# A change to a kernel

A Trainium2 kernel in raw Bass. Each change is traced through the code before it is run; then its result is given, and at the end why.

## The kernel

This version passes the check below. Parts that the changes do not touch are left out, as marked.

~~~python
import concourse.bass as bass
from concourse import mybir
from contextlib import ExitStack
def moe_block(nc, x, w_qkv, w_out, decay_param, router_w, router_b, gate_w, up_w, down_w,
              shared_gate_w, shared_up_w, shared_down_w, w_late, out):
    f32, f16, i32, u32 = mybir.dt.float32, mybir.dt.float16, mybir.dt.int32, mybir.dt.uint32
    ALU = mybir.AluOpType
    ACT = mybir.ActivationFunctionType
    AX = mybir.AxisListType
    P = 128
    NB, S, H = x.shape
    T = NB * S
    NT = T // P
    TS = S // P
    HC = H // P
    HEADS = decay_param.shape[0]
    D = H // HEADS
    E, I, _ = gate_w.shape
    K = 4
    LN_EPS = 1e-5
    DEN_EPS = 1e-6
    IC = I - P
    GU = 2 * I
    GUW = HC * 2 * GU
    DNW = 4 * H
    EW = GUW + DNW
    NE = E + 1
    PREP = 3
    EARLY = PREP * NB
    ROUTED = T * K // P + E
    TILES = NT + ROUTED
    ROUND = 4
    DEEP = 16
    XG = 7
    BATCH = 8
    CAP = T + P
    ROW = 2 * H + 32
    ID_AT, SHARE_AT, EXP_AT = 2 * H, 2 * H + 8, 2 * H + 16
    SCALE = 1.8
    xv = x.rearrange("b (j p) h -> b p j h", p=P)
    ctx = ExitStack()
    with ctx:
        def sb(name, shape, dt):
            return ctx.enter_context(nc.sbuf_tensor(name, shape, dt))
        def ps(name, shape, dt=f32):
            return ctx.enter_context(nc.psum_tensor(name, shape, dt))
        def sem(name):
            return ctx.enter_context(nc.semaphore(name))
        ACCS = 3
        xrow = nc.dram_tensor("xrow_scratch", [T, ROW // 2], f32, kind="Internal").ap()
        xlist = nc.dram_tensor("xlist_scratch", [E * CAP + P, ROW // 2], f32, kind="Internal").ap()
        acc = [nc.dram_tensor(f"acc{n}_scratch", [T + P, H], f32, kind="Internal").ap() for n in range(ACCS)]
# ... lines 53 to 58 left out
        W = sb("W", [P, NE * EW], f16)
        LATE = (NE - EARLY) * EW // 2
        late = W[:, EARLY * EW:NE * EW].bitcast(f32)
        ARENA = 8448
        arena = sb("arena", [P, ARENA], f32)[:, :]
        def carver(region, size):
            at = [0]
            def carve(words):
                a = at[0]
                at[0] += words
                assert at[0] <= size, (at[0], size)
                return region[:, a:at[0]]
            return carve
        carve = carver(late, LATE)
# ... lines 73 to 87 left out
        carve = carver(arena, ARENA)
# ... lines 89 to 96 left out
        LW = GUW // 2 + DNW // 2
        carve = carver(arena, ARENA)
        STAGES = 2
# ... lines 100 to 102 left out
        row_i = carve(ROUTED)[0:1].bitcast(i32)
        pad_i = carve(E)[0:1].bitcast(i32)
        counts, tiles, tile_end = carve(E), carve(E), carve(E)
        ended = [carve(E) for _ in range(2)]
        pad_row = carve(ROW // 2)
        matched, share, token = carve(DEEP * K), carve(DEEP), carve(DEEP).bitcast(i32)
        STAGED = PREP * (3 * H + HC * (I + IC))
        carve = carver(arena[:, STAGED:], ARENA - STAGED)
        xg_words = [carve(ROW // 2) for _ in range(XG)]
        xg = [words.bitcast(f16) for words in xg_words]
        xT = [carve(H).bitcast(f16).rearrange("p (s c t) -> p s c t", s=2, c=HC) for _ in range(2)]
        gate = [carve(I) for _ in range(2)]
        act32 = [carve(I) for _ in range(2)]
        aT_hi = [carve(P // 2).bitcast(f16) for _ in range(2)]
        aT_lo = [carve(P // 2).bitcast(f16) for _ in range(2)]
        aT_tail = [carve(P // 2).bitcast(f16) for _ in range(2)]
        y_sb = [carve(H) for _ in range(ROUND)]
        sums = [[W[:, 2 * H * TS * (ACCS * b + n):2 * H * TS * (ACCS * b + n + 1)].bitcast(f32).rearrange("p (j h) -> p j h", j=TS)
                 for n in range(ACCS)] for b in range(NB)]
        ident32 = sb("ident32", [P, P], f32)
# ... lines 123 to 133 left out
        row = sb("row", [P, 2], f32)
        before = sb("before", [P, P], f16)
# ... lines 136 to 139 left out
        owner = sb("owner", [P, 2], f32)
        first = sb("first", [P, 2], f32)
        first_row = sb("first_row", [P, 2], f32)
# ... lines 143 to 148 left out
        LISTS = 4
# ... lines 150 to 171 left out
        psD = ps("psD", [P, 2, S])
# ... lines 173 to 181 left out
        x1_stored = sem("x1_stored")
        xrow_stored = sem("xrow_stored")
# ... lines 184 to 192 left out
        xn_ready = sem("xn_ready")
# ... lines 194 to 211 left out
        logits_ready = sem("logits_ready")
# ... lines 213 to 227 left out
        counts_ready, pads_ready, pads_listed = sem("counts_ready"), sem("pads_ready"), sem("pads_listed")
        owner_done, owner_turned, tables_done = sem("owner_done"), sem("owner_turned"), sem("tables_done")
# ... lines 230 to 237 left out
        y_ready, y_done = sem("y_ready"), sem("y_done")
# ... lines 239 to 241 left out
        def shared_tile(t):
            return 0 <= t < NT
        def routed_tile(t):
            return NT <= t < TILES
        def a_tile(t):
            return 0 <= t < TILES
        def listed(j):
            return rows_listed[j % LISTS], 16 * K * (j // LISTS + 1)
        def tiles_listed(b):
            return range(3 * (b - 3), 3 * (b - 2)) if 3 <= b < NB else range(3 * (NB - 3), 3 * (NB - 3) + 5) if b == NB else range(0)
        IN_WINDOW = tiles_listed(NB)[-1] + 1
        def y_sent(t):
            if shared_tile(t):
                return y_kept[t % ROUND], 16 * (t // ROUND + 1)
            return y_stored[t % ROUND], 16 * ((t - NT) // ROUND + 1)
        class Step:
            def __init__(self, b):
                self.b = b
                self.past, self.before, self.now, self.after = 2 <= b, 1 <= b <= NB, b < NB, b < NB - 1
        def steps(do):
            for b in range(NB + 1):
                do(Step(b))
        def wait_apart(eng, semaphore, value):
            eng.wait_ge(semaphore, value)
            nc.vector.memset(carrier[:, :], 0.0)
        SLOTS = [("prep", n) for n in range(3)] + [("xn", c) for c in range(HC)] + [("prep", n) for n in range(3, 6)] \
            + [("xn2", j) for j in range(TS)] + [("prep", n) for n in range(6, 9)]
        assert len(SLOTS) == 15
        ORDER = [("rank", 0)] + SLOTS
        def bank_at(kind, n):
            return 2 if kind == "rank" else SLOTS.index((kind, n)) % 3
        def bank_of(kind, n):
            return psT[bank_at(kind, n)]
        def evacuated(kind, n, b):
            if kind == "rank":
                return picks_ranked, b - 1
            if kind == "prep":
                return prep_lo, 9 * b + n + 1
            if kind == "xn2":
                return xT2_ready, TS * (b - 1) + n + 1
            return xnT_ready, HC * (b + 1) + n + 1
        def there(kind, st):
            return {"rank": st.past, "prep": st.now, "xn2": st.before, "xn": st.after}[kind]
        def wait_bank(eng, kind, n, st):
            at = ORDER.index((kind, n))
            for b in range(st.b, -1, -1):
                for other in reversed(ORDER[:at] if b == st.b else ORDER):
                    if there(other[0], Step(b)) and bank_at(*other) == bank_at(kind, n):
                        eng.wait_ge(*evacuated(*other, b))
                        return
            if bank_at(kind, n) < HC:
                eng.wait_ge(*evacuated("xn", bank_at(kind, n), -1))
# ... lines 294 to 311 left out
        def staged(b):
            return 16 * (4 + 2 * PREP) * (b + 1) + 16 * 4
        LATE_N = NE - EARLY
        def late_tile(t):
            return (t - 2) // 3 if 2 <= t < 2 + 3 * LATE_N and (t - 2) % 3 == 0 else None
        WS = 256.0
        @block.sync
        def _(sp):
            row_at = [[sp.alloc_register(f"row_at{half}_{n}") for n in range(BATCH)] for half in range(2)]
            pad_at = [sp.alloc_register(f"pad_at{n}") for n in range(BATCH)]
            row_of = [0] * TILES
            def rows_of(batch):
                sp.load(row_at[batch % 2], row_i[0:1, BATCH * batch:BATCH * (batch + 1)])
                for n, r in enumerate(row_at[batch % 2]):
                    row_of[NT + BATCH * batch + n] = sp.snap(r, min_val=0, max_val=E * CAP)
            def load_late(n):
                if n >= STAGES:
                    sp.wait_ge(late_lo, n - STAGES + 1)
                sp.dma_start(stage[n % STAGES], w_late[n]).then_inc(late_loaded[n % STAGES], 16)
            def load_tile(t):
                c = t % XG
                if t >= XG:
                    sp.wait_ge(x_turned, t - XG + 1)
                    if routed_tile(t - XG):
                        sp.wait_ge(share_picked, t - XG - NT + 1)
                if shared_tile(t):
                    sp.dma_start(xg_words[c][:, 0:H], xrow_tiles[t][:, 0:H]).then_inc(xg_loaded[c], 16)
                else:
                    if t == NT:
                        for j in range(NT - LISTS, NT):
                            sp.wait_ge(*listed(j))
                        sp.wait_ge(pads_listed, 16 * (E + 1))
                    if (t - NT) % BATCH == 0:
                        rows_of((t - NT) // BATCH)
                    sp.dma_start(xg_words[c], xlist[bass.ds(row_of[t], P)]).then_inc(xg_loaded[c], 16)
# ... lines 347 to 354 left out
            def store_payload(b):
                sp.wait_ge(ids_made, b + 1)
                sp.wait_ge(share_done, b + 1)
                sp.dma_start(xrow_v[b][:, :, H:ROW // 2], payload).then_inc(pay_stored, 16)
            def load_list(j):
                if j >= LISTS:
                    sp.wait_ge(*listed(j - LISTS))
                sp.wait_ge(xrow_stored, 16 * (j // TS + 1))
                sp.wait_ge(pay_stored, 16 * (j // TS + 1))
                sp.dma_start(list_row[j % LISTS][:, :], xrow_tiles[j]).then_inc(list_loaded[j % LISTS], 16)
            def step(st):
                b = st.b
                if b == 3:
                    load_list(0)
                if b >= 3:
                    load_list(tiles_listed(b)[1])
                if st.past:
                    store_payload(b - 2)
                if st.before:
                    sp.wait_ge(x1_done, 2 * b)
                    sp.dma_start(x1_v[b - 1], x1_sb).then_inc(x1_stored, 16)
                    sp.wait_ge(split_done, 2 * b)
                    sp.dma_start(xrow_v[b - 1][:, :, 0:H], row_words).then_inc(xrow_stored, 16)
                if st.now:
                    if not st.before:
                        sp.wait_ge(setup_mm, 1)
                    sp.dma_start(x1_sb, xv[b]).then_inc(residual_loaded, 16)
                if b >= 3:
                    for j in tiles_listed(b)[2:]:
                        load_list(j)
                    load_list(tiles_listed(b)[-1] + 1)
                if st.after:
# ... lines 387 to 390 left out
                        sp.dma_start(acc[n][T:T + P], x[0, 0:P]).then_inc(dump_stored, 16)
            steps(step)
            sp.wait_ge(prep_transposed, 9 * NB)
            for n in range(STAGES):
                load_late(n)
            sp.wait_ge(x1_stored, 16 * NB)
            sp.wait_ge(xrow_stored, 16 * NB)
            sp.wait_ge(logits_ready, TS * NB)
            AHEAD = XG - 1
            for t in range(AHEAD):
                load_tile(t)
            for t in range(TILES + ROUND):
                if t + AHEAD < TILES:
                    load_tile(t + AHEAD)
                if t == 1:
                    store_payload(NB - 1)
                if t % 5 in (0, 2):
                    j = IN_WINDOW + 1 + t // 5 * 2 + (t % 5) // 2
                    if j < NT:
                        load_list(j)
                if shared_tile(t - 3):
                    sp.wait_ge(y_done, t - 2)
                    sp.dma_start(acc1_tiles[t - 3], y_sb[(t - 3) % ROUND]).then_inc(y_kept[(t - 3) % ROUND], 16)
                if t % 4 == 3 and t // 4 < E // BATCH:
                    if t // 4 == 0:
                        sp.wait_ge(pads_ready, 2)
                        sp.dma_start(xlist[E * CAP:E * CAP + P], pad_row).then_inc(pads_listed, 16)
                    sp.load(pad_at, pad_i[0:1, BATCH * (t // 4):BATCH * (t // 4 + 1)])
                    for r in pad_at:
                        sp.dma_start(xlist[bass.ds(sp.snap(r, min_val=0, max_val=E * CAP), P)], pad_row).then_inc(pads_listed, 16)
                n = late_tile(t - 1)
                if n is not None and n + STAGES < LATE_N:
                    load_late(n + STAGES)
            for c in range(ROUND):
                sp.wait_ge(*y_sent(TILES - ROUND + c))
            for b in range(NB):
                for n in range(ACCS):
# ... lines 428 to 432 left out
        def w_halves(e, part):
            off = 2 * part * GU if part < HC else GUW
            width = GU if part < HC else 2 * H
            return W[:, e * EW + off:e * EW + off + width], W[:, e * EW + off + width:e * EW + off + 2 * width], width
        def late_gu(n):
            at = (EARLY + n) * EW
            both = W[:, at:at + GUW].rearrange("p (h s n) -> p h s n", h=HC, s=2)
            return both[:, :, 0], both[:, :, 1]
        def late_dn(n):
            at = (EARLY + n) * EW + GUW
            return W[:, at:at + DNW // 2], W[:, at + DNW // 2:at + DNW]
        @block.gpsimd
        def _(pool):
# ... lines 446 to 471 left out
            def k_sum_product(b, c):
                pool.wait_ge(qphi_done, HC * b + c + 1)
                pool.wait_ge(ksum_done, HC * b + c + 1)
                nc.gpsimd.tensor_tensor(qks[c], qphi[c], ksum[c], ALU.mult).then_inc(qks_done, 1)
            def kv_sum_product(b, c):
                pool.wait_ge(kvsum_done, HC * b + c + 1)
                nc.gpsimd.tensor_tensor(kvsum[c], qphi[c], kvsum[c], ALU.mult).then_inc(qkv_done, 1)
            def root(n, b):
                pool.wait_ge(ln_aggr[n], TS * b + TS)
                nc.gpsimd.tensor_tensor(vare[n][:, :], mv[n][:, :, 1], eps[:, :], ALU.add).then_inc(ln_vare[n], 1)
                pool.wait_ge(ln_vare[n], b + 1)
                nc.gpsimd.tensor_tensor(rstd[n][:, :], vare[n][:, :], mhalf[:, :], ALU.pow).then_inc(ln_rstd[n], 1)
            def list_rows(j, which=range(K)):
                for k in which:
                    if k == 0:
                        pool.wait_ge(list_loaded[j % LISTS], 16 * (j // LISTS + 1))
                        pool.wait_ge(dest_done, j // TS + 1)
                    n = K * j + k
                    nc.gpsimd.indirect_dma_start(xlist[:, :], bass.IndirectOffsetOnAxis(ap=dest[:, n:n + 1], axis=0),
                                                 list_row[j % LISTS][:, :], None).then_inc(rows_listed[j % LISTS], 16)
            def number_rows(b):
                if b >= 1:
                    pool.wait_ge(pay_stored, 16 * b)
                nc.gpsimd.iota(ids, [[P, TS], [0, 1]], base=P * TS * b, channel_multiplier=1).then_inc(ids_made, 1)
            def step(st):
                b = st.b
                if b == NB:
                    pool.wait_ge(prep_transposed, 9 * NB)
                    nc.gpsimd.memset(pad_row, 0.0).then_inc(setup_pool, 1)
                    pool.wait_ge(setup_pool, 6)
                    nc.gpsimd.iota(pad_row[:, ID_AT // 2:ID_AT // 2 + 1].bitcast(i32), [[0, 1]], base=T, channel_multiplier=1).then_inc(pads_ready, 1)
                def list_some(a, z):
                    for n in range(a, min(z, K * len(tiles_listed(b)))):
                        list_rows(tiles_listed(b)[n // K], [n % K])
                if st.past:
                    number_rows(b - 2)
                list_some(0, 2)
                if st.after:
                    root(0, b + 1)
                list_some(2, 5)
                if st.now:
                    k_sum_product(b, 0)
                list_some(5, 7)
                if st.before:
                    root(1, b - 1)
                if st.now:
                    kv_sum_product(b, 0)
                if st.before:
                    for h in range(2):
                        part = slice(2 * h, 2 * h + 2)
                        pool.wait_ge(hi_done, 2 * (b - 1) + h + 1)
                        nc.gpsimd.tensor_tensor(rows[:, part, H:2 * H], xn2[:, part], rows[:, part, 0:H], ALU.subtract).then_inc(split_done, 1)
                list_some(7, 10)
                if st.now:
                    k_sum_product(b, 1)
                list_some(10, 12)
                if st.now:
                    kv_sum_product(b, 1)
                list_some(12, 20)
            root(0, 0)
            steps(step)
            number_rows(NB - 1)
            for j in range(IN_WINDOW, NT):
                list_rows(j)
            pool.wait_ge(x1_stored, 16 * NB)
            pool.wait_ge(dump_stored, 16 * 2)
            pool.wait_ge(zeros_stored, 16 * (NB + 1))
# ... lines 539 to 548 left out
        def _(act):
            act.dma_start(decay_in[:, :], decay_param.rearrange("(h o) -> h o", o=1)).then_inc(consts_loaded, 16)
            act.dma_start(rb_row, router_b.rearrange("(o e) -> o e", o=1)).then_inc(consts_loaded, 16)
            act.dma_start(rw_nat, router_w).then_inc(consts_loaded, 16)
            act.dma_start(wout_sb, w_out.rearrange("(c p) n -> p c n", p=P)).then_inc(wattn_loaded, 16)
            act.wait_ge(setup_mm, 1)
            nc.scalar.activation(decay[:, :], psK[:, 0:HC], ACT.Exp, scale=-1.0).then_inc(setup_act, 1)
            nc.scalar.activation(blockones, psQ[:, 0:P], ACT.Copy).then_inc(setup_act, 1)
            nc.scalar.activation(rb[:, :], psV[:, 0:E], ACT.Copy).then_inc(setup_act, 1)
            nc.scalar.activation(rwT[:, :, 0, :], psD[:, 0, 0:HC * E].rearrange("p (c e) -> p c e", c=HC), ACT.Copy).then_inc(setup_act, 1)
            def act_tile(t):
                if a_tile(t):
                    act.wait_ge(gu_ready, t + 1)
                    nc.scalar.activation(gate[t % 2], psG[t % 2][:, 0:I], ACT.Silu, scale=1 / WS).then_inc(silu_done, 1)
                if a_tile(t - 1):
                    u = (t - 1) % 2
                    act.wait_ge(a_turned, t)
                    nc.scalar.activation(aT_hi[u], psA[u][:, 0:P], ACT.Copy).then_inc(aT_hi_done, 1)
                    nc.scalar.activation(aT_tail[u][0:IC], psA[u][0:IC, P:2 * P], ACT.Copy).then_inc(aT_hi_done, 1)
                if a_tile(t - 2):
                    act.wait_ge(y_ready, t - 1)
                    if t - 2 >= ROUND:
                        act.wait_ge(*y_sent(t - 2 - ROUND))
                    if routed_tile(t - 2):
                        act.wait_ge(share_picked, t - 2 - NT + 1)
                        nc.scalar.activation(y_sb[(t - 2) % ROUND], psY[t % 2], ACT.Copy, scale=share[:, (t - 2 - NT) % DEEP:(t - 2 - NT) % DEEP + 1]).then_inc(y_done, 1)
                    else:
                        nc.scalar.activation(y_sb[(t - 2) % ROUND], psY[t % 2], ACT.Copy, scale=1 / WS).then_inc(y_done, 1)
                if t == 0:
                    share_out(NB - 1)
                n = late_tile(t)
                if n is not None:
                    act.wait_ge(late_loaded[n % STAGES], 16 * (n // STAGES + 1))
                    if n == 0:
                        act.wait_ge(proj_ready, 2 * NB)
                        act.wait_ge(attn_done, HC * NB)
                    hi, _ = late_gu(n)
                    nc.scalar.activation(hi, stage[n % STAGES][:, 0:GUW // 2].rearrange("p (h n) -> p h n", h=HC), ACT.Copy, scale=WS).then_inc(late_hi, 1)
                    hi, _ = late_dn(n)
                    nc.scalar.activation(hi, stage[n % STAGES][:, GUW // 2:LW], ACT.Copy, scale=WS).then_inc(late_hi, 1)
            def share_out(b):
                act.wait_ge(share_shifted, b + 1)
                nc.scalar.activation(shares, shares, ACT.Exp).then_inc(share_exp, 1)
            def xn_out(b):
                for c in range(HC):
                    act.wait_ge(xn_transposed, HC * b + c + 1)
                    nc.scalar.activation(xnT[:, c, :], bank_of("xn", c)[:, :], ACT.Copy).then_inc(xnT_ready, 1)
            def prep_out(b, n):
                act.wait_ge(prep_transposed, 9 * b + n + 1)
                dst, _, width = w_halves(PREP * b + n // 3, n % 3)
                nc.scalar.activation(dst, bank_of("prep", n)[:, 0:width], ACT.Copy, scale=WS).then_inc(prep_hi, 1)
            def k_parts(b, c):
                act.wait_ge(k_ready, HC * b + c + 1)
                nc.scalar.activation(kv[c], psK[:, :], ACT.Exp)
                nc.scalar.activation(kphi[c], psK[:, :], ACT.Relu).then_inc(k_acted, 1)
            def q_parts(b, c):
                act.wait_ge(q_ready, HC * b + c + 1)
                nc.scalar.activation(qks[c], psQ[:, :], ACT.Exp)
                nc.scalar.activation(qphi[c], psQ[:, :], ACT.Relu).then_inc(q_acted, 1)
# ... lines 608 to 655 left out
        def _(dve):
            def norm_stats(n, src, b):
                for j in range(TS):
                    nc.vector.bn_stats(stats[n][:, j], src[:, j]).then_inc(ln_stats[n], 1)
                wait_apart(dve, ln_stats[n], TS * b + TS)
                for j in range(TS):
                    nc.vector.bn_aggr(mv[n][:, j], stats[n][:, j]).then_inc(ln_aggr[n], 1)
# ... lines 663 to 672 left out
            def norm(n, dst, src, b, done):
                dve.wait_ge(ln_rstd[n], b + 1)
                for j in range(TS):
                    nc.vector.tensor_scalar(dst[:, j], src[:, j], mv[n][:, j, 0:1], rstd[n][:, j:j + 1],
                                            ALU.subtract, ALU.mult).then_inc(done, 1)
            def phi(b, c):
                n = HC * b + c
                dve.wait_ge(k_acted, n + 1)
                nc.vector.scalar_tensor_tensor(kphi[c], kv[c], 1.0, kphi[c], ALU.min, ALU.add).then_inc(kphi_done, 1)
                dve.wait_ge(q_acted, n + 1)
                nc.vector.scalar_tensor_tensor(qphi[c], qks[c], 1.0, qphi[c], ALU.min, ALU.add).then_inc(qphi_done, 1)
                dve.wait_ge(kphi_done, n + 1)
                nc.vector.tensor_tensor_scan(ksum[c], decay[:, c:c + 1].to_broadcast([P, S]), kphi[c], 0.0, ALU.mult, ALU.add).then_inc(ksum_done, 1)
            def k_times_v(b, c):
                dve.wait_ge(v_ready, HC * b + c + 1)
                if not (isinstance(b, int) and b == 0):
                    dve.wait_ge(attn_done, HC * b)
                nc.vector.tensor_tensor(kv[c], psV[:, :], kphi[c], ALU.mult).then_inc(kv_done, 1)
            def kv_sum(b, c):
                dve.wait_ge(kv_done, HC * b + c + 1)
                nc.vector.tensor_tensor_scan(kvsum[c], decay[:, c:c + 1].to_broadcast([P, S]), kv[c], 0.0, ALU.mult, ALU.add).then_inc(kvsum_done, 1)
            def prep_out(b, n):
                dve.wait_ge(prep_hi, 9 * b + n + 1)
                hi, dst, width = w_halves(PREP * b + n // 3, n % 3)
                nc.vector.scalar_tensor_tensor(dst, bank_of("prep", n)[:, 0:width], WS, hi, ALU.mult, ALU.subtract).then_inc(prep_lo, 1)
            def step(st):
                b = st.b
                if st.before:
                    dve.wait_ge(den_ready, b)
                    nc.vector.tensor_scalar(rden[:, :], psD[:, 0, 0:TS * HEADS], DEN_EPS, None, ALU.max).then_inc(den_clipped, 1)
                    dve.wait_ge(den_clipped, b)
                    nc.vector.reciprocal(rden[:, :], rden[:, :]).then_inc(den_inverted, 1)
                if st.after:
                    dve.wait_ge(x_loaded[(b + 1) % 2], 16 * ((b + 1) // 2 + 1))
                    norm_stats(0, x_sb[(b + 1) % 2], b + 1)
                if st.past:
                    choose(b - 2)
                if st.before:
                    for c in range(HC):
                        if c == 0:
                            dve.wait_ge(rden_turned, b)
                            dve.wait_ge(qkv_done, HC * b)
                        nc.vector.tensor_tensor(attnT[:, c, :], kvsum[c], psD[:, c, :], ALU.mult).then_inc(attn_done, 1)
                if st.now:
                    phi(b, 0)
# ... lines 718 to 760 left out
            def link(instruction):
                links[0] += 1
                instruction.then_inc(chain, 1)
                dve.wait_ge(chain, links[0])
            def choose(b):
                v = nc.vector
                if b >= 1:
                    dve.wait_ge(pay_stored, 16 * b)
                v.tensor_tensor(shares, top8[:, :, 0:K], top8[:, :, 0:1].to_broadcast([P, TS, K]), ALU.subtract).then_inc(share_shifted, 1)
                dve.wait_ge(topi_done, TS * (b + 1))
                v.tensor_copy(row_experts, idx8[:, :, 0:K]).then_inc(exps_done, 1)
                dve.wait_ge(exps_done, b + 1)
                v.tensor_tensor(picks_v, iota_e[:, :].unsqueeze(1).unsqueeze(1).to_broadcast([P, TS, K, E]),
                                row_experts.unsqueeze(3).to_broadcast([P, TS, K, E]), ALU.is_equal).then_inc(picks_made, 1)
                dve.wait_ge(picks_made, b + 1)
                with nc.allow_low_precision(reason="whole numbers up to 4"):
                    v.tensor_reduce(taken[:, :, :], picks_v.rearrange("p j k e -> p j e k"), AX.X, ALU.add).then_inc(taken_done, 1)
                    dve.wait_ge(taken_done, b + 1)
                    link(v.tensor_reduce(taken_sum[:, :], taken[:, :, :].rearrange("p j e -> p e j"), AX.X, ALU.add))
                v.tensor_tensor(seen[(b + 1) % 2][:, :], seen[b % 2][:, :], taken_sum[:, :], ALU.add).then_inc(seen_done, 1)
            picks_v = picks[:, :].rearrange("p (j k e) -> p j k e", j=TS, k=K)
            ranked = picks[:, :].bitcast(mybir.dt.int16)
            ranked_v = ranked.rearrange("p (j k e) -> p j k e", j=TS, k=K)
            def place(b):
                v = nc.vector
                dve.wait_ge(rank_ready, b + 1)
                v.tensor_tensor(ranked_v, picks_v, bank_of("rank", 0)[:, 0:TS * E].rearrange("p (j e) -> p j e", j=TS).unsqueeze(2).to_broadcast([P, TS, K, E]),
                                ALU.mult).then_inc(picks_ranked, 1)
                dve.wait_ge(picks_ranked, b + 1)
                v.tensor_reduce(rank[:, :], ranked.rearrange("p (n e) -> p n e", e=E), AX.X, ALU.add).then_inc(rank_done, 1)
                dve.wait_ge(rank_done, b + 1)
                v.scalar_tensor_tensor(dest[:, TS * K * b:TS * K * (b + 1)].rearrange("p (j k) -> p j k", k=K), row_experts, float(CAP), rank[:, :].rearrange("p (j k) -> p j k", k=K),
                                       ALU.mult, ALU.add).then_inc(dest_done, 1)
                dve.wait_ge(share_exp, b + 1)
                link(v.tensor_reduce(share_sum[:, :], shares, AX.X, ALU.add))
                link(v.reciprocal(share_sum[:, :], share_sum[:, :]))
                v.scalar_tensor_tensor(shares, shares, SCALE / WS, share_sum[:, :].unsqueeze(2).to_broadcast([P, TS, K]),
                                       ALU.mult, ALU.mult).then_inc(share_done, 1)
            def tables():
                v = nc.vector
                dve.wait_ge(counts_ready, 1)
                link(v.tensor_copy(counts[:, :], psD[:, 0, 0:E]))
                v.scalar_tensor_tensor(pad_i[:, :], iota_e[0:1, :], float(CAP), counts[0:1, :], ALU.mult, ALU.add).then_inc(pads_ready, 1)
                link(v.tensor_scalar(tiles_i[:, :], counts[:, :], float(P - 1), None, ALU.add))
                link(v.tensor_scalar(tiles_i[:, :], tiles_i[:, :], P.bit_length() - 1, None, ALU.arith_shift_right))
                link(v.tensor_copy(tiles[:, :], tiles_i[:, :]))
                link(v.tensor_tensor_scan(tile_end[:, :], one[:, :].to_broadcast([P, E]), tiles[:, :], 0.0, ALU.mult, ALU.add))
                for n in range(2):
                    link(v.tensor_scalar(ended[n][:, :], tile_end[:, :], row[:, n:n + 1], None, ALU.is_le, ALU.add, accum_out=owner[:, n:n + 1]))
                    link(v.tensor_tensor(ended[n][:, :], ended[n][:, :], tiles[:, :], ALU.mult))
                    link(v.tensor_reduce(first[:, n:n + 1], ended[n][:, :], AX.X, ALU.add))
                link(v.tensor_tensor(first[:, :], row[:, :], first[:, :], ALU.subtract))
                link(v.scalar_tensor_tensor(first[:, :], owner[:, :], float(E), first[:, :], ALU.is_lt, ALU.mult))
                link(v.tensor_scalar(first_row[:, :], owner[:, :], float(CAP), None, ALU.mult))
                v.scalar_tensor_tensor(first_row[:, :], first[:, :], float(P), first_row[:, :], ALU.mult, ALU.add).then_inc(owner_done, 1)
            def tables_out():
                v = nc.vector
                dve.wait_ge(owner_turned, 1)
                link(v.tensor_copy(owner_all[:, :], psD[:, 0, 0:ROUTED]))
                v.tensor_scalar(owner_i[:, :], owner_all[0:1, :], float(E - 1), float(EW), ALU.min, ALU.mult).then_inc(tables_done, 1)
                v.tensor_copy(row_i[:, :], psD[0:1, 1, 0:ROUTED]).then_inc(tables_done, 1)
            def turn_out(t):
                dve.wait_ge(x_turned, t + 1)
                nc.vector.tensor_copy(xT[t % 2].rearrange("p s c t -> p (s c t)"), psX[t % 2]).then_inc(xT_done, 1)
                if routed_tile(t):
                    if t - NT >= DEEP:
                        dve.wait_ge(y_done, t - DEEP + 1)
                        dve.wait_ge(*y_sent(t - DEEP))
                    n = (t - NT) % DEEP
                    came = xg[t % XG]
                    nc.vector.tensor_copy(token[:, n:n + 1], came[:, ID_AT:ID_AT + 2].bitcast(i32)).then_inc(token_copied, 1)
                    nc.vector.scalar_tensor_tensor(matched[:, n * K:(n + 1) * K], came[:, EXP_AT:EXP_AT + 2 * K].bitcast(f32), owner_all[:, t - NT:t - NT + 1],
                                                   came[:, SHARE_AT:SHARE_AT + 2 * K].bitcast(f32), ALU.is_equal, ALU.mult,
                                                   accum_out=share[:, n:n + 1]).then_inc(share_picked, 1)
            def dve_tile(t):
                if t == 0:
                    turn_out(0)
                    choose(NB - 1)
                if a_tile(t + 1):
                    turn_out(t + 1)
                if a_tile(t):
                    dve.wait_ge(silu_done, t + 1)
                    nc.vector.scalar_tensor_tensor(act32[t % 2], psG[t % 2][:, I:GU], 1 / WS, gate[t % 2], ALU.mult, ALU.mult).then_inc(a_done, 1)
                if a_tile(t - 1):
                    u = (t - 1) % 2
                    dve.wait_ge(aT_hi_done, 2 * t)
                    nc.vector.tensor_tensor(aT_lo[u], psA[u][:, 0:P], aT_hi[u], ALU.subtract)
                    nc.vector.tensor_tensor(aT_tail[u][IC:P], psA[u][0:IC, P:2 * P], aT_tail[u][0:IC], ALU.subtract).then_inc(aT_lo_done, 1)
                if t == 0:
                    place(NB - 1)
                    tables()
                if t == 1:
                    tables_out()
                n = late_tile(t)
                if n is not None:
                    dve.wait_ge(late_hi, 2 * n + 2)
                    hi, lo = late_gu(n)
                    nc.vector.scalar_tensor_tensor(lo, stage[n % STAGES][:, 0:GUW // 2].rearrange("p (h n) -> p h n", h=HC), WS, hi, ALU.mult, ALU.subtract)
                    hi, lo = late_dn(n)
                    nc.vector.scalar_tensor_tensor(lo, stage[n % STAGES][:, GUW // 2:LW], WS, hi, ALU.mult, ALU.subtract).then_inc(late_lo, 1)
            norm(0, xn, x_sb[0], 0, xn_ready)
            dve.wait_ge(route_made, 7)
# ... lines 863 to 871 left out
        def _(pe):
# ... lines 873 to 881 left out
            def xn_in(b):
                pe.wait_ge(xn_ready, TS * b + TS)
                for c in range(HC):
                    for j in range(TS):
                        last = nc.tensor.transpose(bank_of("xn", c)[:, j * P:(j + 1) * P], xn[:, j, c * P:(c + 1) * P], ident32[:, :])
                    last.then_inc(xn_transposed, 1)
# ... lines 888 to 901 left out
            def rank_rows(b):
                pe.wait_ge(taken_done, b + 1)
                wait_bank(pe, "rank", 0, Step(b + 2))
                out_all = bank_of("rank", 0)[:, 0:TS * E]
                nc.tensor.matmul(out_all, before[:, :], taken[:, :, :].rearrange("p j e -> p (j e)"), start=True, stop=False)
                for j in range(1, TS):
                    nc.tensor.matmul(out_all[:, j * E:TS * E], ones16, taken[:, 0:TS - j, :].rearrange("p j e -> p (j e)"), start=False, stop=False)
                if b == 0:
                    pe.wait_ge(route_made, 7)
                else:
                    pe.wait_ge(seen_done, b)
                nc.tensor.matmul(out_all, ones16, seen[b % 2][:, :].unsqueeze(1).to_broadcast([P, TS, E]), start=False, stop=True).then_inc(rank_ready, 1)
            def count():
                pe.wait_ge(seen_done, NB)
                pe.wait_ge(logits_done, NB + 1)
                nc.tensor.matmul(psD[:, 0, 0:E], ones16, seen[NB % 2][:, :], start=True, stop=True).then_inc(counts_ready, 1)
            def turn_owners():
                pe.wait_ge(owner_done, 1)
                for n in range(2):
                    width = min(P, ROUTED - n * P)
                    nc.tensor.matmul(psD[:, 0, n * P:n * P + width], owner[:, n:n + 1].to_broadcast([P, P]), ident32[:, 0:width], start=True, stop=True)
                    last = nc.tensor.transpose(psD[0:1, 1, n * P:(n + 1) * P], first_row[:, n:n + 1], ident32[:, :])
                last.then_inc(owner_turned, 1)
            def turn_in(t):
                pe.wait_ge(xg_loaded[t % XG], 16 * (t // XG + 1))
                for n in range(2 * HC):
                    last = nc.tensor.transpose(psX[t % 2][:, n * P:(n + 1) * P], xg[t % XG][:, n * P:(n + 1) * P], ident16[:, :])
                last.then_inc(x_turned, 1)
            expert_at = [[pe.alloc_register(f"expert_at{half}_{n}") for n in range(BATCH)] for half in range(2)]
            at_of = [0] * TILES
            def experts_of(batch):
                pe.load(expert_at[batch % 2], owner_i[0:1, BATCH * batch:BATCH * (batch + 1)])
                for n, r in enumerate(expert_at[batch % 2]):
                    at_of[NT + BATCH * batch + n] = pe.snap(r, min_val=0, max_val=(E - 1) * EW)
            def weights(t, off, width, height=P):
                if shared_tile(t):
                    return W[0:height, off:off + width]
                return W[0:height, bass.ds(at_of[t] + (EW + off), width)]
            def pe_tile(t):
# ... lines 941 to 962 left out
                if a_tile(t - 1):
                    u = (t - 1) % 2
                    pe.wait_ge(a_done, t)
                    nc.tensor.transpose(psA[u][:, 0:P], act32[u][:, 0:P], ident32[:, :])
                    nc.tensor.transpose(psA[u][0:IC, P:2 * P], act32[u][:, P:I], ident32[:, :]).then_inc(a_turned, 1)
                if t == 2:
                    turn_owners()
                    pe.wait_ge(tables_done, 2)
                if a_tile(t - 2):
                    u = t % 2
# ... lines 973 to 977 left out
            def project(dst, st, c, which, acted, ready):
                n = HC * st.b + c
                if not (isinstance(n, int) and n == 0):
                    pe.wait_ge(acted, n)
                for h in range(HC):
                    last = nc.tensor.matmul(dst[:, :], wqkv_sb[:, h, which * H + c * P:which * H + (c + 1) * P], xnT[:, h, :],
                                            start=(h == 0), stop=(h == HC - 1))
                last.then_inc(ready, 1)
# ... lines 986 to 1043 left out
            def route(b, j):
                pe.wait_ge(xT2_ready, TS * (b - 1) + j + 1)
                if j == 0:
                    pe.wait_ge(x1_done, 2 * b)
                n = 0
                for sx, sw in ((0, 0), (0, 1), (1, 0)):
                    for c in range(HC):
                        last = nc.tensor.matmul(psD[:, 0, j * E:(j + 1) * E], xT2[j % 2][:, sx, c, :], rwT[:, c, sw, :],
                                                start=(n == 0), stop=(n == 3 * HC - 1))
                        n += 1
                last.then_inc(logits_ready, 1)
            def den(b):
                pe.wait_ge(qks_done, HC * b)
                pe.wait_ge(logits_done, b)
                for c in range(HC):
                    for j in range(TS):
                        n = j * HEADS + c * P // D
                        last = nc.tensor.matmul(psD[:, 0, n:n + P // D], qks[c][:, j * P:(j + 1) * P], head_sums, start=True, stop=True)
                last.then_inc(den_ready, 1)
# ... lines 1063 to 1069 left out
_INS = ['L0_attn_x', 'L0_attn_w_qkv', 'L0_attn_w_out', 'L0_attn_decay_param', 'L0_ffn_router_w', 'L0_ffn_router_b',
        'L0_ffn_gate_w', 'L0_ffn_up_w', 'L0_ffn_down_w', 'L0_ffn_shared_gate_w', 'L0_ffn_shared_up_w', 'L0_ffn_shared_down_w']
_OUTS = [((8, 512, 256), 'float32')]
def laid_out(gate, up, down):
    import numpy as _np
    n, i, h = gate.shape
    gu = _np.concatenate([gate, up], axis=1).reshape(n, 2 * i, h // 128, 128).transpose(0, 3, 2, 1).reshape(n, 128, -1)
    turned = down.transpose(0, 2, 1)
    return _np.concatenate([gu, turned[:, :128], _np.concatenate([turned[:, 128:], turned[:, 128:]], axis=1)], axis=2)
def kernel(**inputs):
# ... lines 1080 to 1087 left out
    for name in _INS + ['w_late']:
        a = _np.ascontiguousarray(given[name])
        arrays[f"in_{name}_dram"] = a
        args.append(nc.dram_tensor(f"in_{name}_dram", a.shape, _mybir.dt.from_np(a.dtype), kind="ExternalInput").ap())
    for i, (shape, dtype) in enumerate(_OUTS):
        dt = _mybir.dt.from_np(_np.dtype(dtype))
        args.append(nc.dram_tensor(f"out_{i}_dram", shape, dt, kind="ExternalOutput").ap())
# ... lines 1095 to 1099 left out
~~~

## The check

Each version is built for the chip and then run in the instruction-level simulator with its race detector on. The run must end, and the outputs must be finite and agree with the reference within bounds. A version can fail by a data race, a semaphore race, a deadlock, NaN or inf, wrong values, a read of memory that it has not written, or a refusal by the build. The simulator fills memory that was never written with NaN and refuses most reads of bytes that still belong to an earlier tile.

## Change 1, to the kernel above

~~~diff
--- before.py
+++ after.py
@@ -108,6 +108,7 @@
         matched, share, token = carve(DEEP * K), carve(DEEP), carve(DEEP).bitcast(i32)
         STAGED = PREP * (3 * H + HC * (I + IC))
         carve = carver(arena[:, STAGED:], ARENA - STAGED)
+        y_sb = [carve(H) for _ in range(ROUND)]
         xg_words = [carve(ROW // 2) for _ in range(XG)]
         xg = [words.bitcast(f16) for words in xg_words]
         xT = [carve(H).bitcast(f16).rearrange("p (s c t) -> p s c t", s=2, c=HC) for _ in range(2)]
@@ -116,7 +117,6 @@
         aT_hi = [carve(P // 2).bitcast(f16) for _ in range(2)]
         aT_lo = [carve(P // 2).bitcast(f16) for _ in range(2)]
         aT_tail = [carve(P // 2).bitcast(f16) for _ in range(2)]
-        y_sb = [carve(H) for _ in range(ROUND)]
         sums = [[W[:, 2 * H * TS * (ACCS * b + n):2 * H * TS * (ACCS * b + n + 1)].bitcast(f32).rearrange("p (j h) -> p j h", j=TS)
                  for n in range(ACCS)] for b in range(NB)]
         ident32 = sb("ident32", [P, P], f32)
@@ -313,12 +313,12 @@
             return 16 * (4 + 2 * PREP) * (b + 1) + 16 * 4
         LATE_N = NE - EARLY
         def late_tile(t):
-            return (t - 2) // 3 if 2 <= t < 2 + 3 * LATE_N and (t - 2) % 3 == 0 else None
+            return (t - 5) // 3 if 5 <= t < 5 + 3 * LATE_N and (t - 5) % 3 == 0 else None
         WS = 256.0
         @block.sync
         def _(sp):
             row_at = [[sp.alloc_register(f"row_at{half}_{n}") for n in range(BATCH)] for half in range(2)]
-            pad_at = [sp.alloc_register(f"pad_at{n}") for n in range(BATCH)]
+            pad_at = [sp.alloc_register(f"pad_at{n}") for n in range(4)]
             row_of = [0] * TILES
             def rows_of(batch):
                 sp.load(row_at[batch % 2], row_i[0:1, BATCH * batch:BATCH * (batch + 1)])
@@ -356,6 +356,7 @@
                 sp.wait_ge(ids_made, b + 1)
                 sp.wait_ge(share_done, b + 1)
                 sp.dma_start(xrow_v[b][:, :, H:ROW // 2], payload).then_inc(pay_stored, 16)
+            FIRST = XG
             def load_list(j):
                 if j >= LISTS:
                     sp.wait_ge(*listed(j - LISTS))
@@ -367,7 +368,12 @@
                 if b == 3:
                     load_list(0)
                 if b >= 3:
-                    load_list(tiles_listed(b)[1])
+                    for j in tiles_listed(b)[1:3]:
+                        load_list(j)
+                if b == NB:
+                    sp.wait_ge(xn_ready, TS * NB)
+                    for t in range(FIRST):
+                        load_tile(t)
                 if st.past:
                     store_payload(b - 2)
                 if st.before:
@@ -380,7 +386,7 @@
                         sp.wait_ge(setup_mm, 1)
                     sp.dma_start(x1_sb, xv[b]).then_inc(residual_loaded, 16)
                 if b >= 3:
-                    for j in tiles_listed(b)[2:]:
+                    for j in tiles_listed(b)[3:]:
                         load_list(j)
                     load_list(tiles_listed(b)[-1] + 1)
                 if st.after:
@@ -391,31 +397,26 @@
                         sp.dma_start(acc[n][T:T + P], x[0, 0:P]).then_inc(dump_stored, 16)
             steps(step)
             sp.wait_ge(prep_transposed, 9 * NB)
-            for n in range(STAGES):
-                load_late(n)
-            sp.wait_ge(x1_stored, 16 * NB)
-            sp.wait_ge(xrow_stored, 16 * NB)
-            sp.wait_ge(logits_ready, TS * NB)
             AHEAD = XG - 1
-            for t in range(AHEAD):
-                load_tile(t)
             for t in range(TILES + ROUND):
-                if t + AHEAD < TILES:
+                if AHEAD <= t + AHEAD < TILES and t + AHEAD >= FIRST:
                     load_tile(t + AHEAD)
-                if t == 1:
+                if t < STAGES:
+                    load_late(t)
+                if t == 3:
                     store_payload(NB - 1)
-                if t % 5 in (0, 2):
-                    j = IN_WINDOW + 1 + t // 5 * 2 + (t % 5) // 2
+                if t % 5 in (2, 4):
+                    j = IN_WINDOW + 1 + t // 5 * 2 + (t % 5) // 4
                     if j < NT:
                         load_list(j)
                 if shared_tile(t - 3):
                     sp.wait_ge(y_done, t - 2)
                     sp.dma_start(acc1_tiles[t - 3], y_sb[(t - 3) % ROUND]).then_inc(y_kept[(t - 3) % ROUND], 16)
-                if t % 4 == 3 and t // 4 < E // BATCH:
-                    if t // 4 == 0:
-                        sp.wait_ge(pads_ready, 2)
-                        sp.dma_start(xlist[E * CAP:E * CAP + P], pad_row).then_inc(pads_listed, 16)
-                    sp.load(pad_at, pad_i[0:1, BATCH * (t // 4):BATCH * (t // 4 + 1)])
+                if t == 8:
+                    sp.wait_ge(pads_ready, 2)
+                    sp.dma_start(xlist[E * CAP:E * CAP + P], pad_row).then_inc(pads_listed, 16)
+                if 8 <= t < 8 + E // 4:
+                    sp.load(pad_at, pad_i[0:1, 4 * (t - 8):4 * (t - 7)])
                     for r in pad_at:
                         sp.dma_start(xlist[bass.ds(sp.snap(r, min_val=0, max_val=E * CAP), P)], pad_row).then_inc(pads_listed, 16)
                 n = late_tile(t - 1)
@@ -505,27 +506,26 @@
                         list_rows(tiles_listed(b)[n // K], [n % K])
                 if st.past:
                     number_rows(b - 2)
-                list_some(0, 2)
+                list_some(0, 3)
                 if st.after:
                     root(0, b + 1)
-                list_some(2, 5)
+                list_some(3, 6)
                 if st.now:
                     k_sum_product(b, 0)
-                list_some(5, 7)
+                list_some(6, 8)
                 if st.before:
                     root(1, b - 1)
                 if st.now:
                     kv_sum_product(b, 0)
+                list_some(8, 9)
                 if st.before:
                     for h in range(2):
                         part = slice(2 * h, 2 * h + 2)
                         pool.wait_ge(hi_done, 2 * (b - 1) + h + 1)
                         nc.gpsimd.tensor_tensor(rows[:, part, H:2 * H], xn2[:, part], rows[:, part, 0:H], ALU.subtract).then_inc(split_done, 1)
-                list_some(7, 10)
+                list_some(9, 12)
                 if st.now:
                     k_sum_product(b, 1)
-                list_some(10, 12)
-                if st.now:
                     kv_sum_product(b, 1)
                 list_some(12, 20)
             root(0, 0)
@@ -557,6 +557,8 @@
             nc.scalar.activation(rb[:, :], psV[:, 0:E], ACT.Copy).then_inc(setup_act, 1)
             nc.scalar.activation(rwT[:, :, 0, :], psD[:, 0, 0:HC * E].rearrange("p (c e) -> p c e", c=HC), ACT.Copy).then_inc(setup_act, 1)
             def act_tile(t):
+                if t == 0:
+                    share_out(NB - 1)
                 if a_tile(t):
                     act.wait_ge(gu_ready, t + 1)
                     nc.scalar.activation(gate[t % 2], psG[t % 2][:, 0:I], ACT.Silu, scale=1 / WS).then_inc(silu_done, 1)
@@ -566,6 +568,8 @@
                     nc.scalar.activation(aT_hi[u], psA[u][:, 0:P], ACT.Copy).then_inc(aT_hi_done, 1)
                     nc.scalar.activation(aT_tail[u][0:IC], psA[u][0:IC, P:2 * P], ACT.Copy).then_inc(aT_hi_done, 1)
                 if a_tile(t - 2):
+                    if t == 2:
+                        act.wait_ge(xrow_stored, 16 * NB)
                     act.wait_ge(y_ready, t - 1)
                     if t - 2 >= ROUND:
                         act.wait_ge(*y_sent(t - 2 - ROUND))
@@ -574,8 +578,6 @@
                         nc.scalar.activation(y_sb[(t - 2) % ROUND], psY[t % 2], ACT.Copy, scale=share[:, (t - 2 - NT) % DEEP:(t - 2 - NT) % DEEP + 1]).then_inc(y_done, 1)
                     else:
                         nc.scalar.activation(y_sb[(t - 2) % ROUND], psY[t % 2], ACT.Copy, scale=1 / WS).then_inc(y_done, 1)
-                if t == 0:
-                    share_out(NB - 1)
                 n = late_tile(t)
                 if n is not None:
                     act.wait_ge(late_loaded[n % STAGES], 16 * (n // STAGES + 1))
@@ -707,6 +709,7 @@
                     norm_stats(0, x_sb[(b + 1) % 2], b + 1)
                 if st.past:
                     choose(b - 2)
+                    count_rows(b - 2)
                 if st.before:
                     for c in range(HC):
                         if c == 0:
@@ -769,6 +772,8 @@
                 v.tensor_tensor(shares, top8[:, :, 0:K], top8[:, :, 0:1].to_broadcast([P, TS, K]), ALU.subtract).then_inc(share_shifted, 1)
                 dve.wait_ge(topi_done, TS * (b + 1))
                 v.tensor_copy(row_experts, idx8[:, :, 0:K]).then_inc(exps_done, 1)
+            def count_rows(b):
+                v = nc.vector
                 dve.wait_ge(exps_done, b + 1)
                 v.tensor_tensor(picks_v, iota_e[:, :].unsqueeze(1).unsqueeze(1).to_broadcast([P, TS, K, E]),
                                 row_experts.unsqueeze(3).to_broadcast([P, TS, K, E]), ALU.is_equal).then_inc(picks_made, 1)
@@ -796,19 +801,24 @@
                 link(v.reciprocal(share_sum[:, :], share_sum[:, :]))
                 v.scalar_tensor_tensor(shares, shares, SCALE / WS, share_sum[:, :].unsqueeze(2).to_broadcast([P, TS, K]),
                                        ALU.mult, ALU.mult).then_inc(share_done, 1)
-            def tables():
+            def count_tiles():
                 v = nc.vector
                 dve.wait_ge(counts_ready, 1)
                 link(v.tensor_copy(counts[:, :], psD[:, 0, 0:E]))
                 v.scalar_tensor_tensor(pad_i[:, :], iota_e[0:1, :], float(CAP), counts[0:1, :], ALU.mult, ALU.add).then_inc(pads_ready, 1)
                 link(v.tensor_scalar(tiles_i[:, :], counts[:, :], float(P - 1), None, ALU.add))
+            def end_tiles():
+                v = nc.vector
                 link(v.tensor_scalar(tiles_i[:, :], tiles_i[:, :], P.bit_length() - 1, None, ALU.arith_shift_right))
                 link(v.tensor_copy(tiles[:, :], tiles_i[:, :]))
                 link(v.tensor_tensor_scan(tile_end[:, :], one[:, :].to_broadcast([P, E]), tiles[:, :], 0.0, ALU.mult, ALU.add))
-                for n in range(2):
-                    link(v.tensor_scalar(ended[n][:, :], tile_end[:, :], row[:, n:n + 1], None, ALU.is_le, ALU.add, accum_out=owner[:, n:n + 1]))
-                    link(v.tensor_tensor(ended[n][:, :], ended[n][:, :], tiles[:, :], ALU.mult))
-                    link(v.tensor_reduce(first[:, n:n + 1], ended[n][:, :], AX.X, ALU.add))
+            def own_tiles(n):
+                v = nc.vector
+                link(v.tensor_scalar(ended[n][:, :], tile_end[:, :], row[:, n:n + 1], None, ALU.is_le, ALU.add, accum_out=owner[:, n:n + 1]))
+                link(v.tensor_tensor(ended[n][:, :], ended[n][:, :], tiles[:, :], ALU.mult))
+                link(v.tensor_reduce(first[:, n:n + 1], ended[n][:, :], AX.X, ALU.add))
+            def place_tiles():
+                v = nc.vector
                 link(v.tensor_tensor(first[:, :], row[:, :], first[:, :], ALU.subtract))
                 link(v.scalar_tensor_tensor(first[:, :], owner[:, :], float(E), first[:, :], ALU.is_lt, ALU.mult))
                 link(v.tensor_scalar(first_row[:, :], owner[:, :], float(CAP), None, ALU.mult))
@@ -818,7 +828,7 @@
                 dve.wait_ge(owner_turned, 1)
                 link(v.tensor_copy(owner_all[:, :], psD[:, 0, 0:ROUTED]))
                 v.tensor_scalar(owner_i[:, :], owner_all[0:1, :], float(E - 1), float(EW), ALU.min, ALU.mult).then_inc(tables_done, 1)
-                v.tensor_copy(row_i[:, :], psD[0:1, 1, 0:ROUTED]).then_inc(tables_done, 1)
+                v.tensor_copy(row_i[:, :], psD[0:1, 0, ROUTED:2 * ROUTED]).then_inc(tables_done, 1)
             def turn_out(t):
                 dve.wait_ge(x_turned, t + 1)
                 nc.vector.tensor_copy(xT[t % 2].rearrange("p s c t -> p (s c t)"), psX[t % 2]).then_inc(xT_done, 1)
@@ -834,8 +844,11 @@
                                                    accum_out=share[:, n:n + 1]).then_inc(share_picked, 1)
             def dve_tile(t):
                 if t == 0:
+                    choose(NB - 1)
                     turn_out(0)
-                    choose(NB - 1)
+                    count_rows(NB - 1)
+                if t == 8:
+                    tables_out()
                 if a_tile(t + 1):
                     turn_out(t + 1)
                 if a_tile(t):
@@ -848,9 +861,14 @@
                     nc.vector.tensor_tensor(aT_tail[u][IC:P], psA[u][0:IC, P:2 * P], aT_tail[u][0:IC], ALU.subtract).then_inc(aT_lo_done, 1)
                 if t == 0:
                     place(NB - 1)
-                    tables()
                 if t == 1:
-                    tables_out()
+                    count_tiles()
+                if t == 2:
+                    end_tiles()
+                if t in (3, 4):
+                    own_tiles(t - 3)
+                if t == 5:
+                    place_tiles()
                 n = late_tile(t)
                 if n is not None:
                     dve.wait_ge(late_hi, 2 * n + 2)
@@ -920,7 +938,7 @@
                 for n in range(2):
                     width = min(P, ROUTED - n * P)
                     nc.tensor.matmul(psD[:, 0, n * P:n * P + width], owner[:, n:n + 1].to_broadcast([P, P]), ident32[:, 0:width], start=True, stop=True)
-                    last = nc.tensor.transpose(psD[0:1, 1, n * P:(n + 1) * P], first_row[:, n:n + 1], ident32[:, :])
+                    last = nc.tensor.transpose(psD[0:1, 0, ROUTED + n * P:ROUTED + (n + 1) * P], first_row[:, n:n + 1], ident32[:, :])
                 last.then_inc(owner_turned, 1)
             def turn_in(t):
                 pe.wait_ge(xg_loaded[t % XG], 16 * (t // XG + 1))
@@ -966,6 +984,9 @@
                     nc.tensor.transpose(psA[u][:, 0:P], act32[u][:, 0:P], ident32[:, :])
                     nc.tensor.transpose(psA[u][0:IC, P:2 * P], act32[u][:, P:I], ident32[:, :]).then_inc(a_turned, 1)
                 if t == 2:
+                    pe.wait_ge(pads_ready, 2)
+                if t == 8:
+                    pe.wait_ge(y_done, 5)
                     turn_owners()
                     pe.wait_ge(tables_done, 2)
                 if a_tile(t - 2):
~~~

### Trace

1. The diff, in order.
 - `y_sb` moves to the front of the carve that follows `STAGED`; `xg_words`, `xT`, `gate`, `act32` and `aT_*` shift up by `ROUND * H` words.
 - `late_tile` starts at tile 5 instead of 2. `pad_at` shrinks to 4 registers.
 - SP: `FIRST = XG`; step 3 onward loads `tiles_listed(b)[1:3]`; step NB waits `xn_ready` and loads tiles 0 to 6.
 - SP tile loop: three waits leave (`x1_stored`, `xrow_stored`, `logits_ready`). `load_late` moves to t < STAGES, `store_payload(NB - 1)` to t = 3, the list loads to `t % 5 in (2, 4)`, and the pads to t = 8 onward.
 - Pool: `list_some` is cut at other places.
 - ACT: `share_out(NB - 1)` goes first at t = 0; `xrow_stored` is awaited at t = 2.
 - DVE: `choose` and `tables` are split and spread over t = 0 to 5; `tables_out` goes to t = 8; `row_i` is read from PSUM bank index 0 of `psD`.
 - PE: a `pads_ready` wait at t = 2; `turn_owners` at t = 8 behind `y_done` 5.

2. Sizes. The output is (8, 512, 256), so NB = 8, S = 512, H = 256, T = 4096, NT = 32, TS = 4, HC = 2. `aT_tail[u][IC:P]` takes a source of IC partitions, so IC = 64 and I = 192. E is not printed, so ROUTED = 128 + E. XG = 7, AHEAD = 6, LISTS = 4, K = 4. None of the list counts below depend on E.

3. Does the arena still fit? The same carves happen in another order, with the same total. What lies beneath the moved areas in the attention phase is left out, so the overlay cannot be fully checked. ACT's first `y_sb` write has `act.wait_ge(xrow_stored, 16 * NB)` in front of it. The early `xg` loads have `sp.wait_ge(xn_ready, TS * NB)`. These look like guards for the former users, but the layout lines needed for proof are missing.

4. Early tile loads read `xrow_tiles[0..6]`, which belong to batches 0 and 1. At step 8 SP has already run `load_list(17)`, which waits `xrow_stored` for 16 * 5 = 80. The batch DMAs come one per step, each behind `split_done` of its batch. The DRAM source is therefore complete before the reads.

5. PSUM for the tables. The matmuls write columns 0:128 and 128:ROUTED; the transposes write ROUTED:ROUTED+128 and ROUTED+128:ROUTED+256. These fit 512 columns for E up to 128. Every matmul there is a single one with start=True, and the Trainium skill (PSUM) says that clears bits over the bank but not data, so earlier columns keep their values. DVE reads ROUTED:2*ROUTED, inside the written range for ROUTED up to 256. The aliasing of `psD` with tile buffers is left out; `y_done` 5 covers tiles 0 to 4, thus every even y tile before tile 6.

6. Can the new PE waits hang? At t = 2 PE waits `pads_ready` 2. Pool gives one at step 8, DVE the other in `count_tiles` at t = 1, after work that the former `tables_out` at t = 1 also followed. At t = 8 PE has waited `a_done` 8, supplied by `dve_tile(7)`, and ACT reaches `y_done` 5 in `act_tile(6)`. That needs `y_sent(0)`, stored by SP at t = 3. `tables_out` sits first in `dve_tile(8)` and waits only for `owner_turned`, so it comes in time. Printed lines show no cycle; parts of `pe_tile` are left out.

7. Payload. SP at t = 3 waits `share_done` 8, from `place(7)` in `dve_tile(0)`. That needs `share_exp` from `act_tile(0)`, which itself needs only `share_shifted` from `choose`. `choose(7)` waits `pay_stored` 16 * 7, issued in step 8. This chain closes.

8. Pads: t = 8 sends the dump row plus four; the E // 4 trips start at t = 8 itself, each with slice 4*(t-8):4*(t-7). All E experts are covered if 4 divides E. The total is 16 * (E + 1), as awaited at tile NT. For this to be in time the last trip must be before t = 26, so E // 4 must be at most 18. The former code needed E // 8 groups with its last at t = 4 * (E // 8) - 1; E = 32 would give t = 15 in both.

9. List loads in steps. b = 3 loads 0, 1, 2, 3; b = 4 has range(3, 6) and loads 4, 5, then 6; b = 7 ends with 15. b = 8 has range(15, 20): 16 and 17, then 18 and 19, then 20. IN_WINDOW = 20. So lists 21 to 31, eleven of them, are left to the tile loop.

10. Tile loop, former formula: `t % 5 in (0, 2)`, j = 21 + 2*(t//5) + (t%5)//2. This gives t = 0 → 21, 2 → 22, 5 → 23, 22 → 30 and 25 → 31. New formula: j = 21 + 2*(t//5) + (t%5)//4 at remainders 2 and 4. This gives t = 2 → 21, 4 → 22, 7 → 23, 9 → 24, 12 → 25, 14 → 26, 17 → 27, 19 → 28, 22 → 29, 24 → 30, 27 → 31.

11. When does SP need list 31? In the loop `load_tile(t + AHEAD)` stands first. At t = 26 this is `load_tile(32)`, which is tile NT, and runs
 `for j in range(NT - LISTS, NT): sp.wait_ge(*listed(j))`.
 `listed(31)` is `rows_listed[3]` at 16 * 4 * (31//4 + 1) = 512.

12. Who can bring `rows_listed[3]` to 512? Lists 3, 7, ..., 31 give 64 each, eight lists, so list 31 is required. Pool's `list_rows(31)` first waits `list_loaded[3]` for 16 * 8 = 128. Loads of lists 3 to 27 give 112. The last 16 come from `load_list(31)`, which SP issues at t = 27, after the wait at t = 26. SP waits for Pool and Pool waits for a DMA that SP has not issued. The former code issued it at t = 25, one trip before the wait, so the shift by two trips removed that margin.

13. Could another line load list 31? The printed `load_list` calls are those of SP's `step` and this loop. `j < NT` holds for 31 only at t = 27. Tile 32 is not among the `FIRST` = 7 early loads, and the condition `t + AHEAD >= FIRST` is true at t = 26. Nothing skips the wait. With no routed tile loaded, PE stops at `xg_loaded` for tile 32 and the other engines stop behind it.

14. Other places. `late_tile` starts at t = 5; its first stage loads at SP t = 0 and 1 precede it, and refills follow at t = 6 onward. SP reads `row_i` only after that wait in `load_tile(32)`, which also needs `x_turned` 26, past PE's `tables_done` wait at t = 8.

15. Weighing. The cycle of steps 10 to 12 is certain on every schedule and rests on printed lines. An overlay race in the arena or in PSUM is only possible, since the layout is left out and printed guards stand there. The forecast is a deadlock: SP at trip 26 waiting for `rows_listed[3]` to reach 512, Pool waiting for `list_loaded[3]` to reach 128.

Verdict before the run: it deadlocks (chance of passing: 3 in 100).

### Result

The version deadlocked.

~~~text
DeadlockException: Deadlock detected!
simulate(): machine quiescent with 57 timeline(s) still parked — deadlock:
  core 0 I-10998: parked on SemWait { wait: SyncWait { sync_type: semaphore, id: 208, ant_name: Some("xT_done"), wait_mode: sem_ge_imm, wait_value: Some(32), wait_reg: None }, receive_overhead_ns: 29 }
  core 0 I-11019
~~~

## Trying a fix

Steps 10 to 12 found it: list 31 is issued at trip 27, behind the wait at trip 26. The cut message shows `xT_done` 32 unmet, likely downstream: with trip 26 stuck, ACT lacks `y_sent(23)`, likely leaving DVE short of `late_hi` before `turn_out(31)`. The remainder lines need restoring.

~~~diff
--- before.py
+++ after.py
@@ -406,6 +406,6 @@
                 if t == 3:
                     store_payload(NB - 1)
-                if t % 5 in (2, 4):
-                    j = IN_WINDOW + 1 + t // 5 * 2 + (t % 5) // 4
+                if t % 5 in (0, 2):
+                    j = IN_WINDOW + 1 + t // 5 * 2 + (t % 5) // 2
                     if j < NT:
                         load_list(j)
~~~

Lists 21 to 31 now go out at trips 0, 2, 5 and so on to 25, so list 31 precedes the wait at trip 26. At trip 0, list 21 needs only `listed(17)`, which Pool supplies in step 8. List 28 goes out at trip 17, well after the payload store at trip 3. The main risk is a race over left-out arena or PSUM layout that the deadlock hid; the printed guards make a pass more likely. Chance of passing: 77 in 100.

The patched version passed the check.

The run confirms that list 31 at t = 25 ends the deadlock; the patched version was not run on a chip. The patch cures the fault and gives up only the later list loads. Issuing lists 21 to 31 at even trips 2 to 22 would likely keep the start at trip 2, untested. "list 21 needs only `listed(17)`" is false: `load_list(21)` also waits for `xrow_stored` 96 and `pay_stored` 96. In the route through `late_hi`, the wait for `y_sent(23)` in `act_tile(29)` and the wait for `late_hi` 18 in `dve_tile(29)` are printed. That `late_tile(29)` gives 8 requires an E of at least 32, and neither E nor the line that waits for `xT_done` is printed, so the route stays likely rather than shown.

## Why change 1 failed

The rule comes from the code: SP's waits block in program order, so a load that Pool's increment depends on must be issued before the wait for that increment. Before the change the last list load stood one trip ahead of `load_tile(32)`, and nothing else kept that order. A chip would hang too (not run), because the missing increment depends on an instruction that SP has not reached.

The trace in hindsight. The forecast of a deadlock was right, and steps 10 to 12 decided it. Step 13's "PE stops at `xg_loaded` for tile 32" rested on left-out `pe_tile` lines; the message names `xT_done` 32 and no engine, so that stop is unconfirmed. The step also passed over the unsent y tile 23. Steps 3 and 5 left overlay and `psD` aliasing open. The patched version keeps those changes and passes, so the simulator found no such race; that settles nothing about a chip. No second fault showed.

To carry over. When loads move to later trips of an unrolled queue loop, compute the trip of the last load and compare it with the trip of the first wait that needs it, counting the order inside the trip.
